# A change to a kernel

A Trainium2 kernel in raw Bass. Each change is traced through the code before it is run; then its result is given, and at the end why.

## The inputs

From the reference program:

~~~python
kernel_name = 'mk_perceiver_d1_seqx_r2_e82a37'
~~~

The reference program's inputs, by name, type and shape:

~~~text
x: float32 [2, 128, 512]
ctx_1024: float32 [2, 2048, 512]
L0_xattn_Wq: float32 [512, 512]
L0_xattn_bq: float32 [512]
L0_xattn_Wkv: float32 [512, 1024]
L0_xattn_bkv: float32 [1024]
L0_xattn_Wo: float32 [512, 512]
L0_xattn_bo: float32 [512]
L0_attn_Wq: float32 [512, 512]
L0_attn_Wk: float32 [512, 512]
L0_attn_Wv: float32 [512, 512]
L0_attn_Wo: float32 [512, 512]
L0_attn_bo: float32 [512]
L0_ffn_weight: float32 [512, 512]
L0_ffn_bias: float32 [512]
~~~

## The kernel

This version passes the check below. Parts that the changes do not touch are left out, as marked.

~~~python
import numpy as np
import concourse.bass as bass
from concourse import mybir
from contextlib import ExitStack
F32 = mybir.dt.float32
F32R = mybir.dt.float32r
I32 = mybir.dt.int32
ALU = mybir.AluOpType
ACT = mybir.ActivationFunctionType
AX = mybir.AxisListType
P = 128
B, TQ, E = 2, 128, 512
TK = 2048
H, D = 16, 32
C = E // P
HG = P // D
UK = 512
UT = UK // P
PAIRS = TK // UK
UNITS = B * PAIRS
SLOTS = UT * C
QSCALE = float(D) ** -0.5
LN_EPS = 1e-5
LH = 4
GG = C - 1
HALF = 64
GW = GG * P
NEG = -3.0e38
QB = 32
FP6_MAX = 7.5
ROUND = 1.5 * 2.0 ** 20
PIECES = {0: ("K", 0), 1: None, 2: ("V", 0), 3: None,
          4: ("T", 0), 5: ("K", 1), 6: ("V", 1), 7: None, 8: ("T", 1), 9: ("K", 2),
          10: ("V", 2), 11: ("T", 2), 12: ("K", 3), 13: ("V", 3), 14: ("T", 3), 15: None}
PER_UNIT = 12
HI_PER_UNIT = 12
PRO_PIECES = 16
PRO_HI = 16
def pieces_of(pieces, first_slot, last_slot, done):
    number, split = done
    out = {}
    for s in range(first_slot, last_slot):
        if pieces.get(s):
            kind, index = pieces[s]
            out[s] = (kind, index, number, split)
            number += 1
            split += {"T": 1, "K": 2, "V": 0}[kind]
    return out
HEAD = pieces_of(PIECES, 0, C, (0, 0))
REST = pieces_of(PIECES, C, SLOTS, (2, 2))
T_END = REST[14][2] + 1
LAST_REST = pieces_of({s: p for s, p in PIECES.items() if p and p[0] != "T" and p not in (("V", 2), ("V", 3))},
                      C, SLOTS, (2, 2))
LAST_PIECES = 2 + len(LAST_REST)
LAST_UNIT = pieces_of({0: ("V", 2), 2: ("V", 3)}, 0, SLOTS, (LAST_PIECES - PER_UNIT, 0))
ALL_PIECES = PRO_PIECES + PER_UNIT * (UNITS - 2) + LAST_PIECES + len(LAST_UNIT)
QUANT_SLOTS = [(0, s) for s in (4, 5, 7, 8, 9, 11, 12, 14)] + [(1, s) for s in (2, 3, 4, 5, 7)]
LAST_QUANT_SLOTS = [(UNITS - 2, s) for s in (4, 5, 7, 8, 8, 9, 11, 11, 12, 12, 14, 15, 15)]
QUANT_STEPS = len(QUANT_SLOTS)
FIRST_QUANT = 5
FFN_STEPS = FIRST_QUANT + QUANT_STEPS
FFN_LEAD = 8
WEIGHT_T_SLOTS = {4: 0, 8: 1, 9: 2, 11: 3}
WEIGHT_T_OUT_SLOTS = {5: 0, 9: 1, 10: 2, 12: 3}
OUT_SLOT, ADD_SLOT, NORM_SLOT, NORM_T_OUT_SLOT = 4, 7, 9, 11
CROSS_SLOTS, NORM_T_SLOT, LOCAL_SLOT, GLOBAL_SLOT = (5, 6), 10, 13, 15
def at(u, per_unit, base):
    return base if u is None else u * (2 * per_unit) + base
def q_part(q, rows, j):
    cols = slice((j % 2) * TQ, (j % 2 + 1) * TQ)
    return q[rows, :, :, j // 2, cols].rearrange("p b m q -> p (b m) q")
def q_pair(q, rows, pair):
    return q[rows, :, :, pair].rearrange("p b m n -> p (b m) n")
def flat3(a):
    return a.rearrange("p a b -> p (a b)")
def flat5(t):
    return t[:].rearrange("p a b c d -> p (a b c d)").bitcast(F32)
TAIL_SIGNALS = (
    "out_rows",
    "cross_proj",
# ... lines 81 to 103 left out
    "dots",
    "dots_masked",
    "dots_exp",
    "dots_soft",
# ... lines 108 to 122 left out
def perceiver_block(nc, x, ctx_in, xWq, xbq, xWkv, xbkv, xWo, xbo, aWq, aWk, aWv, aWo, abo, fW, fb, out):
    cx = ExitStack()
    with cx:
        def sb(name, shape, dt=F32):
            return cx.enter_context(nc.sbuf_tensor(name, shape, dt))
        def pb(name):
            return cx.enter_context(nc.psum_tensor(name, [P, 512], F32))
        def sem(name):
            return cx.enter_context(nc.semaphore(name))
        raw = sb("raw", [P, UT, E])
        ctxT_hi = sb("ctxT_hi", [P, 2, C, UK], F32R)
        ctxT_lo = sb("ctxT_lo", [P, 2, C, UK], F32R)
        kT = sb("kT", [P, 2, C, 2, UK], F32R)
        v = sb("v", [P, 2, UT, E])
        vn = sb("vn", [P, 2, E])
        ex = sb("ex", [P, 2, H, TQ])
# ... lines 139 to 144 left out
        bias_rows = sb("bias_rows", [P, 4, E])
        ident = sb("ident", [P, P])
        causal = sb("causal", [P, P])
        blocks = sb("blocks", [P, P])
# ... lines 149 to 159 left out
        with ExitStack() as until_projected:
            wkv_hi, wkv_lo = (
                until_projected.enter_context(nc.sbuf_tensor(name, [P, C, 2 * E], F32R)) for name in ("wkv_hi", "wkv_lo"))
        over_wkv = sb("over_wkv", [P, 4, C, E])
        def flat(t):
            return t.rearrange("p a b c -> p (a b c)") if len(t.shape) == 4 else t.rearrange("p a b -> p (a b)")
        wkv_raw = flat(ex[:]).rearrange("p (c n) -> p c n", c=C)
        wq = v[:, 1]
        xnT = flat(vn[:]).rearrange("p (c b q) -> p c b q", c=C, b=B)
        qs = outT
        wo = raw
        aWq_sb, aWk_sb, aWv_sb, aWo_sb = (over_wkv[:, n] for n in range(4))
        wdT = v[:, 0]
        normT = outT
        fw_f, v_f, vn_f = flat(fw[:]), flat(v[:, 1]), flat(vn[:])
        ex_f = ex[:].rearrange("p t h q -> p (t h q)")
        gq, gq_e, gk_e, gk = (v_f[:, n * GW:(n + 1) * GW] for n in range(4))
        gqT = v_f[:, 4 * GW:5 * GW].rearrange("p (m n) -> p m n", m=GG)
        dots_sb = ex_f[:, 0:1024].rearrange("p (b j k) -> p b j k", j=LH, b=B)
        dotsT = ex_f[:, 1024:2048].rearrange("p (b j k) -> p b j k", j=LH, b=B)
        attnT = ex_f[:, 2048:3072].rearrange("p (m b q) -> p m b q", m=C, b=B)
        kvm = ex_f[:, 3072:3072 + B * GW].rearrange("p (b m n) -> p b m n", b=B, m=GG)
        gv = vn_f[:, 0:GG * (P + 1)].rearrange("p (m n) -> p m n", m=GG)
        lq, lk, lv = (xn[:, :, n * P:(n + 1) * P] for n in range(3))
        score = [pb(f"score{m}") for m in range(C)]
        proj = [pb(f"proj{n}") for n in range(2)]
        att = [pb(f"att{b}") for b in range(B)]
        first_T = [proj[0], proj[1], score[2], score[3]]
        cross_bank = [att[0], score[0]]
        normT_bank = [att[0], score[0]]
        local_bank = [att[0], score[0]]
        gq_bank, gk_bank, gv_bank = proj[0], proj[1], att[0]
        dots_bank = [score[1], score[2], score[3], att[1]]
        gqT_bank = score[0]
        dotsT_bank = [score[1], score[2]]
        kv_bank = [score[3], att[1]]
        glob_bank, loc_bank = att[0], proj[1]
        self_bank = [score[0], proj[0]]
        quantT_bank = [score[1], score[2]]
        ffn_bank = [score[3], att[1]]
        x_loaded, wq_loaded, ctx_loaded, cols_loaded, wo_loaded = (
            sem(n) for n in ("x_loaded", "wq_loaded", "ctx_loaded", "cols_loaded", "wo_loaded"))
        wkv_loaded = [sem(f"wkv_loaded{n}") for n in range(2)]
        rows_loaded = sem("rows_loaded")
        fw_loaded = sem("fw_loaded")
        aw_loaded = {n: sem(f"aw{n}_loaded") for n in "qkvo"}
        consts = sem("consts")
        q_zero = sem("q_zero")
# ... lines 208 to 221 left out
        hi = sem("hi")
        drained = sem("drained")
        scored = sem("scored")
        maxed = sem("maxed")
# ... lines 226 to 228 left out
        mixed = sem("mixed")
# ... lines 230 to 232 left out
        done = {n: sem(n) for n in TAIL_SIGNALS}
        ctx_rows = ctx_in.rearrange("b (i p t) e -> i b p t e", p=P, t=UT)
        def weight(w):
            return w.rearrange("(c p) n -> p c n", p=P)
        block = cx.enter_context(nc.Block())
        @block.sync
        def _(sp):
# ... lines 240 to 256 left out
            sp.wait_ge(piece, PRO_PIECES + PER_UNIT * (UNITS - 3) + T_END)
            sp.dma_start(wo[:], weight(xWo)).then_inc(wo_loaded, 16)
            sp.wait_ge(piece, ALL_PIECES)
            for n, w, place in zip("qkvo", (aWq, aWk, aWv, aWo), (aWq_sb, aWk_sb, aWv_sb, aWo_sb)):
# ... lines 261 to 266 left out
        def _(pool):
            nc.gpsimd.memset(ident[:], 0.0).then_inc(consts, 1)
            nc.gpsimd.memset(minus_half[:], -0.5).then_inc(consts, 1)
            nc.gpsimd.memset(causal[:], 0.0).then_inc(consts, 1)
            nc.gpsimd.memset(blocks[:], 1.0).then_inc(consts, 1)
            pool.wait_ge(consts, 4)
            nc.gpsimd.affine_select(out=ident[:], in_=ident[:], compare_op=ALU.not_equal, fill=1.0, base=0,
                                    pattern=[[-1, P]], channel_multiplier=1).then_inc(consts, 1)
            nc.gpsimd.memset(flat5(q_hi), 0.0).then_inc(q_zero, 1)
# ... lines 276 to 285 left out
            def add_bias(n, b):
                nc.gpsimd.tensor_tensor(xt[:, b], xt[:, b], bias_rows[:, n], ALU.add).then_inc(done["bias_added"], 1)
            def power(b):
                nc.gpsimd.tensor_tensor(rstd[:, b:b + 1], var_eps[:, b:b + 1], minus_half[:, b:b + 1], ALU.pow
                                        ).then_inc(done["rstd_tail"], 1)
            def scale(b, t, count):
                pool.wait_ge(summed, count)
                nc.gpsimd.tensor_tensor(
                    vn[:, t % 2].rearrange("p (h d) -> p h d", h=H), v[:, b, t].rearrange("p (h d) -> p h d", h=H),
                    rsums[:, t % 2].unsqueeze(2).to_broadcast([P, H, D]), ALU.mult).then_inc(scaled, 1)
# ... lines 296 to 299 left out
            with pool.Fori(0, PAIRS - 1) as i:
                for b in range(B):
                    for t in range(UT):
                        scale(b, t, i * (2 * UT) + (UT * b + t + 1))
            for t in range(UT):
                scale(0, t, UT * (UNITS - 2) + t + 1)
            scale(1, 0, UT * (UNITS - 1) + 1)
            pool.wait_ge(done["var_ready"], 1)
            power(0)
            for t in (1, 2):
                scale(1, t, UT * (UNITS - 1) + t + 1)
            pool.wait_ge(done["norm_ready"], 1)
            add_bias(2, 0)
            pool.wait_ge(mixed, B + UT * UNITS)
            nc.gpsimd.memset(gv[:, :, P:P + 1], 1.0).then_inc(done["attn_zero"], 1)
            nc.gpsimd.memset(attnT[:, 1:, :, 0:HALF], 0.0).then_inc(done["attn_zero"], 1)
# ... lines 316 to 326 left out
        def _(act):
            act.dma_start(wkv_raw[:, :, 0:E], weight(xWkv)[:, :, 0:E]).then_inc(wkv_loaded[0], 16)
            act.dma_start(bq_col[:], xbq.rearrange("(m p) -> p m", p=P), allow_slow_non_contiguous=True
                          ).then_inc(cols_loaded, 16)
            act.dma_start(bk_col[:], xbkv[0:E].rearrange("(m p) -> p m", p=P), allow_slow_non_contiguous=True
                          ).then_inc(cols_loaded, 16)
            act.dma_start(wkv_raw[:, :, E:], weight(xWkv)[:, :, E:]).then_inc(wkv_loaded[1], 16)
            def split_weight(n):
                act.wait_ge(wkv_loaded[n // C], 16)
                cols = slice(n * P, (n + 1) * P)
                nc.scalar.activation(wkv_hi[:, :, cols], wkv_raw[:, :, cols], ACT.Copy).then_inc(w_hi, 1)
            def split_T(c, par, bank, count):
                act.wait_ge(piece, count)
                nc.scalar.activation(ctxT_hi[:, par, c], bank[:], ACT.Copy).then_inc(hi, 1)
            def split_K(m, par, bank, count):
                act.wait_ge(piece, count)
                for pair in range(2):
                    rows = slice(pair * 2 * D, (pair + 1) * 2 * D)
                    nc.scalar.activation(kT[rows, par, m, pair], bank[rows], ACT.Identity,
                                         bias=bk_col[rows, m:m + 1]).then_inc(hi, 1)
            for c in range(C):
                split_T(c, 0, first_T[c], c + 1)
            for n in range(C):
                split_weight(n)
            act.wait_ge(cols_loaded, 32)
            split_K(0, 0, proj[0], C + 1)
            for b in range(B):
                act.wait_ge(xT_done, b + 1)
                nc.scalar.activation(xnT[:, :, b], score[b][:].rearrange("p (c q) -> p c q", c=C),
                                     ACT.Copy).then_inc(xT_out, 1)
            for m in range(1, C):
                split_K(m, 0, proj[m % 2], C + m + 1)
            for n in range(C, 2 * C):
                split_weight(n)
            act.wait_ge(bq_ready, 1)
            for m in range(C):
                act.wait_ge(q_done, 2 * (m // 2) + 2)
                nc.scalar.activation(qs[:, :, m], score[2 + m // 2][:, (m % 2) * 256:(m % 2) * 256 + 256]
                                     .rearrange("p (b q) -> p b q", b=B), ACT.Identity,
                                     bias=bq_col[:, m:m + 1], scale=QSCALE).then_inc(q_out, 1)
            for c in range(C):
                split_T(c, 1, proj[c % 2], 2 * C + c + 1)
            act.wait_ge(q_out, C)
            act.wait_ge(q_zero, 2)
            for j in range(HG):
                rows = slice(D * j, D * j + D)
                nc.scalar.activation(q_part(q_hi, rows, j), qs[rows].rearrange("p b m q -> p (b m) q"), ACT.Copy
                                     ).then_inc(q_split, 1)
            act.wait_ge(q_split, HG)
            nc.scalar.activation(q_pair(q_hi, slice(2 * D, P), 0), q_pair(q_hi, slice(0, 2 * D), 0).bitcast(F32),
                                 ACT.Copy).then_inc(q_copied, 1)
            def attention(u, uc, b, slots, pieces):
                for s in slots:
                    t, m = divmod(s, C)
                    act.wait_ge(maxed, at(u, SLOTS, SLOTS * uc + s + 1))
                    if m == 0 and not (u is None and uc == 0 and t == 0):
                        act.wait_ge(mixed, at(u, UT, B + UT * uc + t - 1))
                    for j in range(HG):
                        h = HG * m + j
                        ins = nc.scalar.activation(ex[:, t % 2, h], score[m][:, j * TQ:(j + 1) * TQ], ACT.Exp,
                                                   bias=negmax[:, m, j:j + 1], accum_out=sums[:, t % 2, h:h + 1])
                    ins.then_inc(exped, 1)
                    if s in pieces and pieces[s][0] != "V":
                        kind, c, number, _ = pieces[s]
                        split = split_K if kind == "K" else split_T
                        split(c, 1 - b if kind == "K" else b, proj[number % 2],
                              at(u, PER_UNIT, PRO_PIECES + PER_UNIT * uc + number + 1))
                    if u is None and uc == UNITS - 1:
                        if s in WEIGHT_T_OUT_SLOTS:
                            r = WEIGHT_T_OUT_SLOTS[s]
                            act.wait_ge(done["w_T"], r + 1)
                            if r == 0:
                                act.wait_ge(scaled, UT * (UNITS - 1))
                            nc.scalar.activation(wdT[:, :, r * P:(r + 1) * P],
                                                 proj[r % 2][:].rearrange("p (c o) -> p c o", c=C),
                                                 ACT.Copy).then_inc(done["w_T_out"], 1)
            def local_out(b):
                act.wait_ge(done["local_done"], b + 1)
                nc.scalar.activation(lq[:, b], local_bank[b][:, 0:P], ACT.Copy, scale=QSCALE
                                     ).then_inc(done["local_out"], 1)
                nc.scalar.activation(xn[:, b, P:3 * P], local_bank[b][:, P:3 * P], ACT.Copy
                                     ).then_inc(done["local_out"], 1)
# ... lines 409 to 416 left out
            def local_exp(b):
                act.wait_ge(done["dots_masked"], b + 1)
                for j in range(LH):
                    g = LH * b + j
                    ins = nc.scalar.activation(dots_sb[:, b, j], dots_sb[:, b, j], ACT.Exp,
                                               bias=small[:, 4, g:g + 1], accum_out=small[:, 5, g:g + 1])
                ins.then_inc(done["dots_exp"], 1)
            def dots_T_out(b):
                act.wait_ge(done["dots_T"], b + 1)
                nc.scalar.activation(dotsT[:, b].rearrange("p j k -> p (j k)"), dotsT_bank[b][:], ACT.Copy
                                     ).then_inc(done["dots_T_out"], 1)
# ... lines 428 to 447 left out
            for b in range(B):
                act.wait_ge(done["quant_T"], b + 1)
                nc.scalar.activation(flat3(normT[:, b]), quantT_bank[b][:], ACT.Copy).then_inc(done["quant_T_out"], 1)
        @block.tensor
        def _(pe):
            def transposed(c, par, bank, raw_wait):
                if c == 0:
                    pe.wait_ge(ctx_loaded, raw_wait)
                for t in range(UT):
                    ins = nc.tensor.transpose(bank[:, t * P:(t + 1) * P], raw[:, t, c * P:(c + 1) * P], ident[:])
                ins.then_inc(piece, 1)
            def keys(m, par, bank, last_chunk=None):
                for c in range(C):
                    if last_chunk is not None and c == C - 1:
                        pe.wait_ge(drained, last_chunk)
                    w = slice(m * P, (m + 1) * P)
                    nc.tensor.matmul(proj[bank][:], wkv_hi[:, c, w], ctxT_hi[:, par, c], start=c == 0, stop=False)
                    nc.tensor.matmul(proj[bank][:], wkv_hi[:, c, w], ctxT_lo[:, par, c], start=False, stop=False)
                    ins = nc.tensor.matmul(proj[bank][:], wkv_lo[:, c, w], ctxT_hi[:, par, c],
                                           start=False, stop=c == C - 1)
                ins.then_inc(piece, 1)
            def values(t, par, bank):
                for c in range(C):
                    k = slice(t * P, (t + 1) * P)
                    nc.tensor.matmul(proj[bank][:], ctxT_hi[:, par, c, k], wkv_hi[:, c, E:], start=c == 0, stop=False)
                    nc.tensor.matmul(proj[bank][:], ctxT_hi[:, par, c, k], wkv_lo[:, c, E:], start=False, stop=False)
                    ins = nc.tensor.matmul(proj[bank][:], ctxT_lo[:, par, c, k], wkv_hi[:, c, E:],
                                           start=False, stop=c == C - 1)
                ins.then_inc(piece, 1)
            pe.wait_ge(consts, 5)
            for c in range(C):
                transposed(c, 0, first_T[c], 16)
            pe.wait_ge(drained, C)
            def first_keys(m):
                pe.wait_ge(w_ready, m + 1)
                pe.wait_ge(drained, C + m - 1)
                keys(m, 0, m % 2)
            first_keys(0)
            for b in range(B):
                pe.wait_ge(xn_ready, b + 1)
                for c in range(C):
                    ins = nc.tensor.transpose(score[b][:, c * P:(c + 1) * P], xn[:, b, c * P:(c + 1) * P], ident[:])
                ins.then_inc(xT_done, 1)
            for m in range(1, C):
                first_keys(m)
            pe.wait_ge(xT_out, B)
            pe.wait_ge(wq_loaded, 16)
            for m in range(C):
                for c in range(C):
                    ins = nc.tensor.matmul(score[2 + m // 2][:, (m % 2) * 256:(m % 2) * 256 + 256],
                                           wq[:, c, m * P:(m + 1) * P], xnT[:, c].rearrange("p b q -> p (b q)"),
                                           start=c == 0, stop=c == C - 1)
                ins.then_inc(q_done, 1)
            for n in range(2 * C, 3 * C):
                pe.wait_ge(drained, n - 1)
                transposed(n - 2 * C, 1, proj[n % 2], 32)
            pe.wait_ge(w_ready, 2 * C)
            for n in range(3 * C, 4 * C):
                pe.wait_ge(drained, n - 1)
                values(n - 3 * C, 0, n % 2)
            pe.wait_ge(q_ready, HG + 1)
            pe.wait_ge(q_copied, 1)
            pe.wait_ge(mixed, B)
            def mix(b, t, count):
                pe.wait_ge(scaled, count)
                for m in range(C):
                    for j in range(HG):
                        h = HG * m + j
                        ins = nc.tensor.matmul(att[b][D * j:D * j + D, m * TQ:(m + 1) * TQ],
                                               vn[:, t % 2, h * D:(h + 1) * D], ex[:, t % 2, h],
                                               start=False, stop=True, skip_group_check=True)
                ins.then_inc(mixed, 1)
            def attention(u, uc, b, slots, pieces):
                ahead = b if uc == UNITS - 1 else 1 - b
                for s in slots:
                    t, m = divmod(s, C)
                    if s >= C or not (u is None and uc == 0):
                        pe.wait_ge(exped, at(u, SLOTS, SLOTS * uc + s - C + 1))
                    k = slice(t * P, (t + 1) * P)
                    for pair in range(2):
                        heads = score[m][:, pair * 2 * TQ:(pair + 1) * 2 * TQ]
                        nc.tensor.matmul(heads, kT[:, b, m, pair, k], q_hi[:, b, m, pair], start=True, stop=False)
                        ins = nc.tensor.matmul(heads, kT[:, b, m, pair, k], q_lo[:, b, m, pair],
                                               start=False, stop=True)
                    ins.then_inc(scored, 1)
                    if s in pieces:
                        kind, c, number, _ = pieces[s]
                        pe.wait_ge(drained, at(u, PER_UNIT, PRO_PIECES + PER_UNIT * uc + number - 1))
                        if kind == "K":
                            keys(c, 1 - b, number % 2,
                                 None if c else at(u, PER_UNIT, PRO_PIECES + PER_UNIT * uc))
                        elif kind == "V":
                            values(c, ahead, number % 2)
                        else:
                            transposed(c, b, proj[number % 2], at(u, 16, 16 * (uc + 3)))
                    if m == C - 1 and not (u is None and uc == 0 and t == 0):
                        before = (t - 1) % UT
                        mix(b if t else 1 - b, before, at(u, UT, UT * uc + t))
                    if u is None and uc == UNITS - 1:
                        beside_last_unit(s)
            def beside_last_unit(s):
                if s in WEIGHT_T_SLOTS:
                    r = WEIGHT_T_SLOTS[s]
                    pe.wait_ge(done["w_quant"], C)
                    pe.wait_ge(drained, ALL_PIECES)
                    if r >= 2:
                        pe.wait_ge(done["w_T_out"], r - 1)
                    for c in range(C):
                        ins = nc.tensor.transpose(proj[r % 2][:, c * P:(c + 1) * P],
                                                  fw[:, r, c * P:(c + 1) * P], ident[:])
                    ins.then_inc(done["w_T"], 1)
                if s in CROSS_SLOTS:
# ... lines 560 to 570 left out
            def cross(b, groups):
                pe.wait_ge(wo_loaded, 16)
                pe.wait_ge(done["out_rows"], b + 1)
                for m in groups:
                    ins = nc.tensor.matmul(cross_bank[b][:], outT[:, b, m], wo[:, m], start=m == 0, stop=m == C - 1)
                if m == C - 1:
                    ins.then_inc(done["cross_proj"], 1)
            def transpose_rows(b):
                pe.wait_ge(done["norm_ready"], b + 1)
                for c in range(C):
                    ins = nc.tensor.transpose(normT_bank[b][:, c * P:(c + 1) * P], xn[:, b, c * P:(c + 1) * P], ident[:])
                ins.then_inc(done["norm_T"], 1)
            def local(b):
                pe.wait_ge(done["norm_T_out"], b + 1)
                for n, w in enumerate((aWq_sb, aWk_sb, aWv_sb)):
                    for c in range(C):
                        tokens, dims = normT[:, b, c], w[:, c, 0:P]
                        lhsT, rhs = (tokens, dims) if n == 2 else (dims, tokens)
                        ins = nc.tensor.matmul(local_bank[b][:, n * P:(n + 1) * P], lhsT, rhs,
                                               start=c == 0, stop=c == C - 1)
                ins.then_inc(done["local_done"], 1)
            def global_part(b, bank, half, w, signal):
                for c in range(C):
                    ins = nc.tensor.matmul(bank[b * HALF:(b + 1) * HALF, 0:GW],
                                           normT[:, b, c, half * HALF:(half + 1) * HALF], w[:, c, P:],
                                           start=c == 0, stop=c == C - 1)
                ins.then_inc(done[signal], 1)
            attention(None, 0, 0, range(0, C), HEAD)
            with pe.Fori(0, PAIRS - 1) as i:
                attention(i, 0, 0, range(C, SLOTS), REST)
                attention(i, 1, 1, range(0, C), HEAD)
                attention(i, 1, 1, range(C, SLOTS), REST)
                attention(i, 2, 0, range(0, C), HEAD)
            attention(None, UNITS - 2, 0, range(C, SLOTS), LAST_REST)
            attention(None, UNITS - 1, 1, range(0, SLOTS), LAST_UNIT)
            mix(1, UT - 1, UT * UNITS)
            def dots(b):
                pe.wait_ge(done["local_out"], 2 * b + 2)
                for j in range(LH):
                    ins = nc.tensor.matmul(dots_bank[j][:, b * TQ:(b + 1) * TQ], lq[D * j:D * j + D, b],
                                           lk[D * j:D * j + D, b], start=True, stop=True)
                ins.then_inc(done["dots"], 1)
            def transpose_dots(b):
                pe.wait_ge(done["dots_soft"], b + 1)
                pe.wait_ge(done["dots_masked"], B)
                for j in range(LH):
                    ins = nc.tensor.transpose(dotsT_bank[b][:, j * P:(j + 1) * P], dots_sb[:, b, j], ident[:])
                ins.then_inc(done["dots_T"], 1)
            def keep_clock(n):
                pe.wait_ge(done["dots_masked"], B)
                for _ in range(n):
                    nc.tensor.matmul(dots_bank[1][:], ident[:], wo[:, 0], start=True, stop=True)
            cross(1, range(C))
            dots(0)
            pe.wait_ge(done["w_T_out"], C)
            global_part(0, gk_bank, 0, aWk_sb, "gk_done")
            transpose_rows(1)
            local(1)
            global_part(1, gq_bank, 1, aWq_sb, "gq_done")
            dots(1)
            global_part(1, gk_bank, 0, aWk_sb, "gk_done")
            for b in range(B):
                global_part(b, gv_bank, 0, aWv_sb, "gv_done")
            pe.wait_ge(done["gq_soft"], 1)
            for m in range(GG):
                ins = nc.tensor.transpose(gqT_bank[:, m * P:(m + 1) * P], gq_e[:, m * P:(m + 1) * P], ident[:])
            ins.then_inc(done["gq_T"], 1)
            transpose_dots(0)
            pe.wait_ge(done["gk_ready"], 1)
            pe.wait_ge(done["gv_out"], 1)
            for b in range(B):
                rows = slice(HALF * b, HALF * (b + 1))
                for m in range(GG):
                    ins = nc.tensor.matmul(kv_bank[b][:, m * (P + 1):(m + 1) * (P + 1)],
                                           gk[rows, m * P:(m + 1) * P], gv[rows, m], start=True, stop=True)
                ins.then_inc(done["kv_done"], 1)
            transpose_dots(1)
            pe.wait_ge(done["gq_T_out"], 1)
            for b in range(B):
                pe.wait_ge(done["kv_ready"], b + 1)
                for m in range(GG):
                    n = B * m + b
                    ins = nc.tensor.matmul(glob_bank[:, n * HALF:(n + 1) * HALF], kvm[:, b, m],
                                           gqT[:, m, b * HALF:(b + 1) * HALF], start=True, stop=True)
            ins.then_inc(done["glob_done"], 1)
            pe.wait_ge(done["dots_T_out"], B)
            for b in range(B):
                for j in range(LH):
                    ins = nc.tensor.matmul(loc_bank[D * j:D * j + D, b * TQ:(b + 1) * TQ], lv[:, b, D * j:D * j + D],
                                           dotsT[:, b, j], start=True, stop=True)
            ins.then_inc(done["loc_done"], 1)
            pe.wait_ge(done["glob_out"], 1)
            pe.wait_ge(done["attn_zero"], 2)
            pe.wait_ge(aw_loaded["o"], 16)
            for b in range(B):
                for m in (1, 2, 3, 0):
                    if m == 0:
                        pe.wait_ge(done["loc_out"], 1)
                    ins = nc.tensor.matmul(self_bank[b][:], attnT[:, m, b], aWo_sb[:, m], start=m == 1, stop=m == 0)
                ins.then_inc(done["self_proj"], 1)
            for b in range(B):
                if b:
                    keep_clock(3)
                pe.wait_ge(done["quantised"], b + 1)
                for c in range(C):
                    ins = nc.tensor.transpose(quantT_bank[b][:, c * P:(c + 1) * P], xn[:, b, c * P:(c + 1) * P], ident[:])
                ins.then_inc(done["quant_T"], 1)
                pe.wait_ge(done["quant_T_out"], b + 1)
                for c in range(C):
                    ins = nc.tensor.matmul(ffn_bank[b][:], normT[:, b, c], wdT[:, c], start=c == 0, stop=c == C - 1)
                ins.then_inc(done["ffn_done"], 1)
        @block.vector
        def _(dve):
            steps = [0]
            def link(ins):
                steps[0] += 1
                ins.then_inc(dve_step, 1)
                dve.wait_ge(dve_step, steps[0])
            def variance(b):
                link(nc.vector.bn_stats(stats[:, b], xt[:, b]))
                link(nc.vector.bn_aggr(mv[:, b], stats[:, b]))
                return nc.vector.tensor_scalar(var_eps[:, b:b + 1], mv[:, b, 1:2], LN_EPS, None, ALU.add)
            def normalise(b):
                return nc.vector.tensor_scalar(xn[:, b], xt[:, b], mv[:, b, 0:1], rstd[:, b:b + 1],
                                               ALU.subtract, ALU.mult)
            def residual(b, bank, bias_count):
                dve.wait_ge(done["bias_added"], bias_count)
                link(nc.vector.tensor_tensor(xt[:, b], bank[:], xt[:, b], ALU.add))
                variance(b).then_inc(done["var_ready"], 1)
            def quantise(step, src, y, p2, t, amax, rscale, scale):
                nb = src.shape[1] // QB
                V = nc.vector
                def by_block(a):
                    return a.rearrange("p (n k) -> p n k", k=QB)
                def wide(s):
                    return s.unsqueeze(2).to_broadcast([P, nb, QB])
                return {
                    0: lambda: V.tensor_reduce(amax, by_block(src), AX.X, ALU.max, apply_absolute_value=True),
                    1: lambda: V.tensor_scalar(scale, amax, 1.0 / FP6_MAX, 1e-30, ALU.mult, ALU.max),
                    2: lambda: V.reciprocal(rscale, scale),
# ... lines 711 to 722 left out
            for b in range(B):
                nc.vector.memset(att[b][:], 0.0).then_inc(mixed, 1)
            def low_weight(n):
                cols = slice(n * P, (n + 1) * P)
                dve.wait_ge(w_hi, n + 1)
                nc.vector.tensor_tensor(wkv_lo[:, :, cols], wkv_raw[:, :, cols], wkv_hi[:, :, cols].bitcast(F32),
                                        ALU.subtract).then_inc(w_ready, 1)
            def drain_T(c, par, bank, hi_count):
                dve.wait_ge(hi, hi_count)
                nc.vector.tensor_tensor(ctxT_lo[:, par, c], bank[:], ctxT_hi[:, par, c].bitcast(F32),
                                        ALU.subtract).then_inc(drained, 1)
            def drain_K(m, par, bank, hi_count):
                for pair in range(2):
                    dve.wait_ge(hi, hi_count + pair)
                    rows = slice(pair * 2 * D, (pair + 1) * 2 * D)
                    others = slice((1 - pair) * 2 * D, (2 - pair) * 2 * D)
                    ins = nc.vector.scalar_tensor_tensor(
                        kT[others, par, m, pair], bank[rows], bk_col[rows, m:m + 1],
                        kT[rows, par, m, pair].bitcast(F32), ALU.add, ALU.subtract)
                ins.then_inc(drained, 1)
            def drain_V(t, par, bank, count):
                dve.wait_ge(piece, count)
                nc.vector.tensor_tensor(v[:, par, t], bank[:], bias_rows[:, 0], ALU.add).then_inc(drained, 1)
            for c in range(C):
                drain_T(c, 0, first_T[c], c + 1)
            low_weight(0)
            dve.wait_ge(x_loaded, 16)
            for b in range(B):
                variance(b).then_inc(var_first, 1)
            dve.wait_ge(rstd_first, 1)
            for b in range(B):
                normalise(b).then_inc(xn_ready, 1)
            for n in range(1, C):
                low_weight(n)
            dve.wait_ge(cols_loaded, 32)
            nc.vector.tensor_scalar(bq_col[:], bq_col[:], QSCALE, None, ALU.mult).then_inc(bq_ready, 1)
            for m in range(C):
                drain_K(m, 0, proj[m % 2], C + 2 * m + 1)
            for n in range(C, 2 * C):
                low_weight(n)
            for c in range(C):
                drain_T(c, 1, proj[c % 2], 3 * C + c + 1)
            dve.wait_ge(rows_loaded, 16 * 4)
            dve.wait_ge(q_done, C)
            for j in range(HG):
                rows = slice(D * j, D * j + D)
                dve.wait_ge(q_split, j + 1)
                nc.vector.tensor_tensor(q_part(q_lo, rows, j), qs[rows].rearrange("p b m q -> p (b m) q"),
                                        q_part(q_hi, rows, j).bitcast(F32), ALU.subtract).then_inc(q_ready, 1)
                if j:
                    drain_V(j - 1, 0, proj[(j - 1) % 2], 3 * C + j)
            nc.vector.tensor_copy(q_pair(q_hi, slice(0, 2 * D), 1), q_pair(q_hi, slice(2 * D, P), 1).bitcast(F32)
                                  ).then_inc(q_ready, 1)
            drain_V(UT - 1, 0, proj[(UT - 1) % 2], 4 * C)
            def attention(u, uc, b, slots, pieces):
                ahead = b if uc == UNITS - 1 else 1 - b
                for s in slots:
                    t, m = divmod(s, C)
                    dve.wait_ge(scored, at(u, SLOTS, SLOTS * uc + s + 1))
                    nc.vector.tensor_reduce(negmax[:, m], score[m][:].rearrange("p (j q) -> p j q", j=HG), AX.X,
                                            ALU.max, negate=True).then_inc(maxed, 1)
                    if m == 1 and not (u is None and uc == 0 and t == 0):
                        dve.wait_ge(exped, at(u, SLOTS, SLOTS * uc + s - 1))
                        nc.vector.reciprocal(rsums[:, (t - 1) % 2], sums[:, (t - 1) % 2]).then_inc(summed, 1)
                    if s - 1 in slots and s - 1 in pieces:
                        kind, c, number, split = pieces[s - 1]
                        if kind == "V":
                            drain_V(c, ahead, proj[number % 2], at(u, PER_UNIT, PRO_PIECES + PER_UNIT * uc + number + 1))
                        else:
                            drain = drain_K if kind == "K" else drain_T
                            drain(c, 1 - b if kind == "K" else b, proj[number % 2],
                                  at(u, HI_PER_UNIT, PRO_HI + HI_PER_UNIT * uc + split + 1))
                    quant_slots = LAST_QUANT_SLOTS if u is None else QUANT_SLOTS
                    for step in range(QUANT_STEPS):
                        if quant_slots[step] == (uc, s):
# ... lines 798 to 800 left out
            def quantise_weight(u, step):
                links = QUANT_STEPS - 1
                if step == 0:
                    dve.wait_ge(fw_loaded, 16)
                else:
                    dve.wait_ge(quant_step, links * (C - 1) + step if u is None else u * links + step)
                row = fw[:, C - 1] if u is None else fw[:, bass.ds(u, 1)].rearrange("p o e -> p (o e)")
                quantise(step, row, xn[:, 0], xn[:, 1], flat3(outT[:, 1]), *(small[:, n, 0:16] for n in range(3))
                         ).then_inc(quant_step if step < links else done["w_quant"], 1)
            def rows_out(b):
                dve.wait_ge(mixed, B + UT * (UNITS - 1 + b))
                nc.vector.tensor_copy(flat3(outT[:, b]), att[b][:]).then_inc(done["out_rows"], 1)
            def norm_T_out(b):
                dve.wait_ge(done["norm_T"], b + 1)
                nc.vector.tensor_copy(flat3(normT[:, b]), normT_bank[b][:]).then_inc(done["norm_T_out"], 1)
            def beside_last_unit(s):
                if s == OUT_SLOT:
                    rows_out(0)
                if s == ADD_SLOT:
                    dve.wait_ge(done["cross_proj"], 1)
                    residual(0, cross_bank[0], B)
                if s == NORM_SLOT:
                    dve.wait_ge(done["rstd_tail"], 1)
                    normalise(0).then_inc(done["norm_ready"], 1)
                if s == NORM_T_OUT_SLOT:
                    norm_T_out(0)
# ... lines 827 to 835 left out
            link(nc.vector.reciprocal(rsums[:, 1], sums[:, 1]))
            dve.wait_ge(scaled, UT * UNITS - 1)
            dve.wait_ge(mixed, B + UT * UNITS - 2)
            nc.vector.tensor_tensor(
                vn[:, 1].rearrange("p (h d) -> p h d", h=H), v[:, 1, UT - 1].rearrange("p (h d) -> p h d", h=H),
                rsums[:, 1].unsqueeze(2).to_broadcast([P, H, D]), ALU.mult).then_inc(scaled, 1)
            def mask_dots(b):
                dve.wait_ge(done["dots"], b + 1)
                for j in range(LH):
                    ins = nc.vector.tensor_tensor(dots_sb[:, b, j], dots_bank[j][:, b * TQ:(b + 1) * TQ], causal[:],
                                                  ALU.add)
                link(ins)
                if b == 0:
                    norm_T_out(1)
                nc.vector.tensor_reduce(small[:, 4, LH * b:LH * b + LH], dots_sb[:, b], AX.X, ALU.max, negate=True
                                        ).then_inc(done["dots_masked"], 1)
            def soften_dots(b):
                dve.wait_ge(done["dots_exp"], b + 1)
                g = slice(LH * b, LH * b + LH)
                link(nc.vector.reciprocal(small[:, 7, g], small[:, 5, g]))
                nc.vector.tensor_tensor(dots_sb[:, b], dots_sb[:, b], small[:, 7, g].unsqueeze(2).to_broadcast([P, LH, TQ]),
                                        ALU.mult).then_inc(done["dots_soft"], 1)
# ... lines 858 to 866 left out
            def by_head(a):
                return a.rearrange("p (h d) -> p h d", d=D)
            def over_dims(a):
                return a.unsqueeze(2).to_broadcast([P, GW // D, D])
# ... lines 871 to 898 left out
            def ffn_step(b, n):
                V = nc.vector
                cols = slice(b * E, (b + 1) * E)
                if n == 0:
                    dve.wait_ge(done["self_proj"], b + 1)
                    dve.wait_ge(done["bias_added"], B + B)
                    ins = V.tensor_tensor(xt[:, b], self_bank[b][:], xt[:, b], ALU.add)
                else:
                    dve.wait_ge(rows_step[b], n)
                    if n == 1:
# ... lines 909 to 913 left out
                    elif n == 4:
                        dve.wait_ge(done["rstd_tail"], B + b + 1)
                        ins = normalise(b)
                    else:
                        ins = quantise(n - FIRST_QUANT, xn[:, b], fw_f[:, cols], fw_f[:, B * E:][:, cols], vn_f[:, cols],
                                       *(small[:, k, 16 * b:16 * b + 16] for k in range(3)))
                ins.then_inc(rows_step[b] if n < FFN_STEPS - 1 else done["quantised"], 1)
            for n in range(FFN_STEPS + FFN_LEAD):
                if n < FFN_STEPS:
# ... lines 923 to 929 left out
_INS = ["x", "ctx_1024", "L0_xattn_Wq", "L0_xattn_bq", "L0_xattn_Wkv", "L0_xattn_bkv", "L0_xattn_Wo", "L0_xattn_bo",
        "L0_attn_Wq", "L0_attn_Wk", "L0_attn_Wv", "L0_attn_Wo", "L0_attn_bo", "L0_ffn_weight", "L0_ffn_bias"]
def kernel(**inputs):
# ... lines 933 to 938 left out
    for name in _INS:
        a = _np.ascontiguousarray(inputs[name])
        arrays[f"in_{name}"] = a
        args.append(nc.dram_tensor(f"in_{name}", a.shape, _mybir.dt.from_np(a.dtype), kind="ExternalInput").ap())
    args.append(nc.dram_tensor("result", (2, 128, 512), _mybir.dt.float32, kind="ExternalOutput").ap())
# ... lines 944 to 946 left out
~~~

## The check

Each version is built for the chip and then run in the instruction-level simulator with its race detector on. The run must end, and the outputs must be finite and agree with the reference within bounds. A version can fail by a data race, a semaphore race, a deadlock, NaN or inf, wrong values, a read of memory that it has not written, or a refusal by the build. The simulator fills memory that was never written with NaN and refuses most reads of bytes that still belong to an earlier tile.

## Change 1, to the kernel above

~~~diff
--- before.py
+++ after.py
@@ -57,6 +57,7 @@
 QUANT_SLOTS = [(0, s) for s in (4, 5, 7, 8, 9, 11, 12, 14)] + [(1, s) for s in (2, 3, 4, 5, 7)]
 LAST_QUANT_SLOTS = [(UNITS - 2, s) for s in (4, 5, 7, 8, 8, 9, 11, 11, 12, 12, 14, 15, 15)]
 QUANT_STEPS = len(QUANT_SLOTS)
+WARM_UP = 10
 FIRST_QUANT = 5
 FFN_STEPS = FIRST_QUANT + QUANT_STEPS
 FFN_LEAD = 8
@@ -184,6 +185,7 @@
         score = [pb(f"score{m}") for m in range(C)]
         proj = [pb(f"proj{n}") for n in range(2)]
         att = [pb(f"att{b}") for b in range(B)]
+        second_T = [proj[0], proj[1], score[0], score[1]]
         first_T = [proj[0], proj[1], score[2], score[3]]
         cross_bank = [att[0], score[0]]
         normT_bank = [att[0], score[0]]
@@ -346,7 +348,9 @@
                                          bias=bk_col[rows, m:m + 1]).then_inc(hi, 1)
             for c in range(C):
                 split_T(c, 0, first_T[c], c + 1)
-            for n in range(C):
+                if c == 1:
+                    split_weight(0)
+            for n in range(1, C):
                 split_weight(n)
             act.wait_ge(cols_loaded, 32)
             split_K(0, 0, proj[0], C + 1)
@@ -365,7 +369,7 @@
                                      .rearrange("p (b q) -> p b q", b=B), ACT.Identity,
                                      bias=bq_col[:, m:m + 1], scale=QSCALE).then_inc(q_out, 1)
             for c in range(C):
-                split_T(c, 1, proj[c % 2], 2 * C + c + 1)
+                split_T(c, 1, second_T[c], 2 * C + c + 1)
             act.wait_ge(q_out, C)
             act.wait_ge(q_zero, 2)
             for j in range(HG):
@@ -474,14 +478,20 @@
                     ins = nc.tensor.matmul(proj[bank][:], ctxT_lo[:, par, c, k], wkv_hi[:, c, E:],
                                            start=False, stop=c == C - 1)
                 ins.then_inc(piece, 1)
+            def keep_clock(n, rhs):
+                for _ in range(n):
+                    nc.tensor.matmul(att[0][:, 0:rhs.shape[1]], ident[:], rhs, start=True, stop=True)
             pe.wait_ge(consts, 5)
+            keep_clock(WARM_UP, ident[:])
             for c in range(C):
                 transposed(c, 0, first_T[c], 16)
-            pe.wait_ge(drained, C)
             def first_keys(m):
                 pe.wait_ge(w_ready, m + 1)
-                pe.wait_ge(drained, C + m - 1)
-                keys(m, 0, m % 2)
+                if m == 0:
+                    pe.wait_ge(drained, C - 1)
+                else:
+                    pe.wait_ge(drained, C + m - 1)
+                keys(m, 0, m % 2, None if m else C)
             first_keys(0)
             for b in range(B):
                 pe.wait_ge(xn_ready, b + 1)
@@ -498,13 +508,14 @@
                                            wq[:, c, m * P:(m + 1) * P], xnT[:, c].rearrange("p b q -> p (b q)"),
                                            start=c == 0, stop=c == C - 1)
                 ins.then_inc(q_done, 1)
-            for n in range(2 * C, 3 * C):
-                pe.wait_ge(drained, n - 1)
-                transposed(n - 2 * C, 1, proj[n % 2], 32)
+            for c in range(C):
+                if c < 2:
+                    pe.wait_ge(drained, 2 * C + c - 1)
+                transposed(c, 1, second_T[c], 32)
             pe.wait_ge(w_ready, 2 * C)
-            for n in range(3 * C, 4 * C):
-                pe.wait_ge(drained, n - 1)
-                values(n - 3 * C, 0, n % 2)
+            for t in range(UT):
+                pe.wait_ge(drained, 2 * C + t + 1 if t < 2 else 3 * C + t - 1)
+                values(t, 0, t % 2)
             pe.wait_ge(q_ready, HG + 1)
             pe.wait_ge(q_copied, 1)
             pe.wait_ge(mixed, B)
@@ -616,10 +627,6 @@
                 for j in range(LH):
                     ins = nc.tensor.transpose(dotsT_bank[b][:, j * P:(j + 1) * P], dots_sb[:, b, j], ident[:])
                 ins.then_inc(done["dots_T"], 1)
-            def keep_clock(n):
-                pe.wait_ge(done["dots_masked"], B)
-                for _ in range(n):
-                    nc.tensor.matmul(dots_bank[1][:], ident[:], wo[:, 0], start=True, stop=True)
             cross(1, range(C))
             dots(0)
             pe.wait_ge(done["w_T_out"], C)
@@ -644,7 +651,9 @@
                     ins = nc.tensor.matmul(kv_bank[b][:, m * (P + 1):(m + 1) * (P + 1)],
                                            gk[rows, m * P:(m + 1) * P], gv[rows, m], start=True, stop=True)
                 ins.then_inc(done["kv_done"], 1)
+            keep_clock(1, wo[:, 0])
             transpose_dots(1)
+            keep_clock(1, wo[:, 0])
             pe.wait_ge(done["gq_T_out"], 1)
             for b in range(B):
                 pe.wait_ge(done["kv_ready"], b + 1)
@@ -669,8 +678,7 @@
                     ins = nc.tensor.matmul(self_bank[b][:], attnT[:, m, b], aWo_sb[:, m], start=m == 1, stop=m == 0)
                 ins.then_inc(done["self_proj"], 1)
             for b in range(B):
-                if b:
-                    keep_clock(3)
+                keep_clock((8, 0)[b], wo[:, 0])
                 pe.wait_ge(done["quantised"], b + 1)
                 for c in range(C):
                     ins = nc.tensor.transpose(quantT_bank[b][:, c * P:(c + 1) * P], xn[:, b, c * P:(c + 1) * P], ident[:])
@@ -745,7 +753,8 @@
                 nc.vector.tensor_tensor(v[:, par, t], bank[:], bias_rows[:, 0], ALU.add).then_inc(drained, 1)
             for c in range(C):
                 drain_T(c, 0, first_T[c], c + 1)
-            low_weight(0)
+                if c == 1:
+                    low_weight(0)
             dve.wait_ge(x_loaded, 16)
             for b in range(B):
                 variance(b).then_inc(var_first, 1)
@@ -761,7 +770,7 @@
             for n in range(C, 2 * C):
                 low_weight(n)
             for c in range(C):
-                drain_T(c, 1, proj[c % 2], 3 * C + c + 1)
+                drain_T(c, 1, second_T[c], 3 * C + c + 1)
             dve.wait_ge(rows_loaded, 16 * 4)
             dve.wait_ge(q_done, C)
             for j in range(HG):
~~~

### Trace

1. The hunks in order.
 - Constants: `WARM_UP = 10`.
 - Banks: `second_T = [proj[0], proj[1], score[0], score[1]]`.
 - Scalar: `split_weight(0)` moves between `split_T` 1 and 2; the second `split_T` loop reads `second_T`.
 - Tensor: a new `keep_clock(n, rhs)` writes `att[0]`; ten calls' worth run right after `pe.wait_ge(consts, 5)`.
 - Tensor: the wait `drained >= C` before the first keys becomes `C - 1`, with `C` inside `keys` at the last chunk.
 - Tensor: the transposes for parity 1 go to `second_T`, with waits only for c < 2; the `values` waits change.
 - Tensor tail: the old `keep_clock` on `dots_bank[1]` with its `dots_masked` wait goes; new calls surround `transpose_dots(1)` and run 8 times before the first quantised transpose.
 - Vector: `low_weight(0)` moves after `drain_T` 1; the second `drain_T` loop reads `second_T`.

2. `split_weight(0)` and `low_weight(0)` moved. Do the counts shift? `w_hi` and `w_ready` are increased only by these functions, in the order n = 0..7 both before and after. `hi` still rises 1..4 over the first four `split_T` calls. On Vector, `drain_T` 0 and 1 need `hi` 1 and 2, and `low_weight(0)` needs `w_hi` 1, which Scalar produces right after `split_T` 1. Scalar's `split_T` 1 needs `piece` 2, which the tensor engine reaches without any Vector work. No cycle is formed.

3. The first keys. Scores of `drained`: T gives 1..4, K gives 5..8, second T gives 9..12, V gives 13..16. `keys(0, 0, 0, C)` writes `proj[0]`, whose earlier tile T0 is drained at 1; the wait is 3. Chunks 0, 1, 2 of `ctxT_lo` are ready at 1, 2, 3, and chunk 3 at 4, where `pe.wait_ge(drained, last_chunk)` stands with 4. `ctxT_hi` is covered since each drain waits for `hi`. For m = 1 the wait is 4, and `proj[1]` was drained at 2. For m = 3 the wait is 6, K1's drain on `proj[1]`. The counts fit.

4. Second transposes. For c = 0 the wait is 2·4 + 0 − 1 = 7, K2's drain, which frees `proj[0]`; for c = 1 it is 8, K3's, which frees `proj[1]`. For c = 2 and 3 the banks are `score[0]` and `score[1]`. Who read them last? Scalar's `xnT` copies, closed by `pe.wait_ge(xT_out, B)` earlier on the tensor queue. The query products use `score[2]` and `score[3]` only, so they are not touched.

5. The values. t = 0 waits 9 and t = 1 waits 10: T0 and T1 out of `proj[0]` and `proj[1]`. t = 2 waits 4·3 + 2 − 1 = 13, the drain of V0 from `proj[0]`; t = 3 waits 14, V1 from `proj[1]`. `drain_V` counts 3C + j = 13.. on `piece` are unchanged, as 4 T, 4 K, 4 T and 4 V pieces are still issued in that order. Scores in `score[0]` and `score[1]` begin only after `values(2)` saw 13, past the drains 11 and 12. That suspicion closes.

6. Tail uses of `keep_clock`, on `att[0]`. The bank is `gv_bank` and `glob_bank` there. The first single call comes after `pe.wait_ge(done["gv_out"], 1)`, so the gv data has been taken out. The second comes before the `glob_bank` products, which are on the same tensor queue and open with `start=True`. PSUM writes of matmuls land in issue order, as the Trainium skill's PSUM page says. The eight before `quantised` follow `pe.wait_ge(done["glob_out"], 1)`. The operand `wo[:, 0]` is `raw`, [128, 512] fp32, last loaded under `wo_loaded`, which `cross` waited for. A 512-column fp32 output fills one bank.

7. The dropped `dots_masked` wait. It guarded a write to `dots_bank[1]`, which is no longer made. `transpose_dots` keeps its own `pe.wait_ge(done["dots_masked"], B)`, and `quantT_bank` is reached after `dots_T_out` has been waited for. Nothing else is left uncovered by the removal.

8. The warm-up itself: `keep_clock(WARM_UP, ident[:])` issues ten products into `att[0][:, 0:128]`, all partitions, `start=True`. `ident` is complete, since the fifth `consts` increment is the `affine_select`. Who else touches `att[0]` then? Vector runs `nc.vector.memset(att[b][:], 0.0).then_inc(mixed, 1)` for b = 0 and 1, ahead of its first drain. Is there an order between the two writes? The warm-up follows only `pe.wait_ge(consts, 5)`, and `consts` is raised by the Pool engine's memsets and select. The tensor engine's wait on `mixed`, `pe.wait_ge(mixed, B)`, stands much later, after `values`. In the other direction, the memset has no printed wait, and the warm-up products carry no increment for anything to wait on. In the old code the first tensor write to `att[0]` was in `mix`, after that `mixed` wait, so the pair was ordered. Now nothing orders them. It is a write against a write on one bank in all four quadrants; the PSUM page of the Trainium skill names such an overlap between Vector and the tensor engine a bank collision and asks for a semaphore between them.

9. What would either order leave? If the memset came last, the zeros would stand and the mixes, `start=False`, would add onto zero or overwrite. If the warm-up came last, which is plausible since Pool must first run four memsets and a select, `att[0][:, 0:128]` would hold ident·ident, the identity, with its written bits set. `mix` with `start=False` would then add head sums onto ones along the diagonal, and `rows_out(0)` would copy them out. So the order matters to the values as well: the unordered pair is a fault, not a harmless overlap.

10. The left-out lines 711 to 722 belong to `quantise` and whatever precedes the memsets; an order there would need a signal from the tensor engine after the warm-up, and the printed diff adds none: the first tensor increment after it is `piece` in `transposed`. If Vector had waited for that `piece`, the passing code would have had to hold its memsets behind loaded context, for which no printed line gives a sign.

11. Weighing: steps 2 to 7 close on counts. Step 8 is a pair of unordered writes to `att[0]` on every schedule, met at the very start, before the wrong batch 0 values of step 9 could be compared. The forecast is that the race detector reports the warm-up against the memset.

Verdict before the run: it fails with a data race (chance of passing: 4 in 100).

### Result

The version failed with a data race.

~~~text
PsumBankConflict: PSUM bank conflict (core 0): PE WRITE(att0) and the earlier DVE WRITE(att0) both use PSUM bank 6, partitions 0-31, and nothing orders them: the earlier instruction is DVE instruction #1 and engine PE is only synchronized with DVE instructions through #0.
Prior Instruction I-2311 : DVE Memset out=[dt.float32@att0_set:[[512, 128], [1, 512]]] mode=Const constant=0  update:S[mixed]++1
Current Instruction I-832 :  PE Matmult wait:S[consts]>=5 out=[dt.float32@att0_set:[[512, 128], [1, 128]]] in=[dt.float32@ident_set:[[128, 128], [1, 128]], dt.float32@ident_set:[[128, 128], [1, 128]]] start_tensor_calc=True stop_tensor_calc=True tile_size=(128, 128) tile_position=(0, 0) 
~~~

## Trying a fix

Step 8 found it: I-832 is the warm-up, I-2311 Vector's memset, bank 6 `att[0]`. A repair must separate them; by step 9, waiting on `mixed` would leave the identity behind. `score[0]` suits the warm-up: its next user is the tensor engine's `xT_done` transposes.

~~~diff
--- before.py
+++ after.py
@@ -479,9 +479,9 @@
                                            start=False, stop=c == C - 1)
                 ins.then_inc(piece, 1)
-            def keep_clock(n, rhs):
+            def keep_clock(n, rhs, bank=att[0]):
                 for _ in range(n):
-                    nc.tensor.matmul(att[0][:, 0:rhs.shape[1]], ident[:], rhs, start=True, stop=True)
+                    nc.tensor.matmul(bank[:, 0:rhs.shape[1]], ident[:], rhs, start=True, stop=True)
             pe.wait_ge(consts, 5)
-            keep_clock(WARM_UP, ident[:])
+            keep_clock(WARM_UP, ident[:], score[0])
             for c in range(C):
                 transposed(c, 0, first_T[c], 16)
~~~

With `score[0]`, the warm-up meets no other engine: Scalar first reads that bank after `xT_done`, which follows the warm-up on the tensor queue, and the transposes overwrite every column. `att[0]` keeps its zeros until `mix`. No count moves. The remaining risk is a hidden fault in the tail calls, whose `gv_out` and `glob_out` producers are left out; each wait likely covers the whole read of the bank. Chance of passing: 89 in 100.

The patched version passed the check.

The run confirms the cause: with the warm-up on `score[0]`, the collision is gone and the outputs pass, in the simulator, not on a chip. The patch cures the fault, adds no wait and gives up nothing of the change. Another idle bank such as `score[1]` would serve too. The forecast's "likely" about `gv_out` and `glob_out` rests on left-out lines; the pass agrees with it, but no run tested those tail calls alone.

## Why change 1 failed

The deciding rule is in the Trainium skill's PSUM page: TensorE and VectorE must be ordered by semaphore on a bank and quadrant. Before the change, `pe.wait_ge(mixed, B)` ahead of `mix` gave that order.

The pair could go wrong on a chip too (not run): overlap raises the collision error, and if the warm-up lands last, the identity stays under `mix`, whose `start=False` products add onto it, since the matmul has set the written bits.

The trace in hindsight. The forecast was right, and step 8 decided it. Step 6 rests on left-out lines, since the code that raises `gv_out` and `glob_out` is not printed; the patched version keeps those tail calls on `att[0]` and passed, which supports the step in the simulator only. Step 10 reasoned about left-out lines 711 to 722; the message settles it: the memset ran as the earlier instruction, so it was not held behind the warm-up. Step 9's identity left in the bank stays not run, since the checker stopped first.

To carry over. When matmuls are added ahead of existing work, check which other engines read or write the bank and quadrants they write, whether a semaphore orders each such access with them, and whether a later `start=False` product would add onto what they leave there.
